# A change to a kernel

A Trainium2 kernel in raw Bass. Each change is traced through the code before it is run; then its result is given, and at the end why.

## The inputs

From the reference program:

~~~python
kernel_name = 'mk_adaln_ffn_d4_seqx_r4_2f38bd'
~~~

The reference program's inputs, by name, type and shape:

~~~text
x: float32 [32, 64, 1024]
cond_128: float32 [32, 128]
fside_S_0: float32 [64]
L0_cond_W0: float32 [128, 128]
L0_cond_b0: float32 [128]
L0_cond_W1: float32 [128, 128]
L0_cond_b1: float32 [128]
L0_cond_W2: float32 [128, 8]
L0_cond_b2: float32 [8]
L0_cond_weight: float32 [8, 64, 64, 1]
L0_cond_bias_k: float32 [8, 64]
L0_ffn_route_w: float32 [8, 1024]
L0_ffn_A: float32 [8, 16, 1024]
L0_ffn_Bw: float32 [8, 1024, 16]
L1_cond_weight: float32 [64, 16, 9]
L1_cond_c_weight: float32 [64, 128]
L1_ffn_weight: float32 [1024, 1024]
L1_ffn_bias: float32 [1024]
L2_cond_weight: float32 [64, 16, 9]
L2_cond_c_weight: float32 [64, 128]
L2_ffn_base_w: float32 [1024, 1024]
L2_ffn_base_b: float32 [1024]
L2_ffn_A: float32 [64, 1024]
L2_ffn_B: float32 [16, 1024, 64]
L2_ffn_router_w: float32 [16, 1024]
L3_cond_W0: float32 [128, 128]
L3_cond_b0: float32 [128]
L3_cond_W1: float32 [128, 128]
L3_cond_b1: float32 [128]
L3_cond_W2: float32 [128, 8]
L3_cond_b2: float32 [8]
L3_cond_weight: float32 [8, 64, 64, 1]
L3_cond_bias_k: float32 [8, 64]
L3_ffn_gate_w: float32 [1024, 8]
L3_ffn_up_w: float32 [1024, 2048]
L3_ffn_down_w: float32 [2048, 1024]
L3_ffn_fc1_w: float32 [1024, 512]
L3_ffn_fc2_w: float32 [512, 1024]
L3_ffn_expert_w: float32 [512, 512]
L3_ffn_ln_gamma: float32 [1024]
L3_ffn_ln_beta: float32 [1024]
~~~

## The kernel

This version passes the check below. Parts that the changes do not touch are left out, as marked.

~~~python
from contextlib import ExitStack
import concourse.bass as bass
from concourse import mybir
F32 = mybir.dt.float32
F32R = mybir.dt.float32r
ALU = mybir.AluOpType
ACT = mybir.ActivationFunctionType
AX = mybir.AxisListType
P = 128
BATCH, CH, D = 32, 64, 1024
NT = BATCH * CH // P
KC = D // P
HALF = D // 2
# ... lines 14 to 25 left out
LN_EPS = 1e-5
BIG = 3.0e38
PACK = [("cT", BATCH), ("w0_0", P), ("w0_1", P), ("w1_0", P), ("w1_1", P), ("w2_0", NK), ("w2_1", NK), ("b0_0", 1), ("b0_1", 1),
        ("b1_0", 1), ("b1_1", 1), ("cw", 2 * CH)]
KR = BATCH + NK
SMALL = D
BF16, I32 = mybir.dt.bfloat16, mybir.dt.int32
PAIRS = 2 * NT * P
NEXP = PAIRS // P + E2 - 1
NGRP = -(-NEXP // 4)
RW = R2 + 1
LOWER, UPPER = 18368, 83904
TABLES = 161728
# ... lines 39 to 47 stand in the diff
        if at > origin:
            room.enter_context(nc.sbuf_tensor("below_" + name, [P, (at - origin) // 4], F32))
        return room.enter_context(nc.sbuf_tensor(name, shape, dt))
class Scope:
    def __init__(self, nc, ctx):
        self.nc, self.ctx, self.owned = nc, ctx, []
    def sb(self, name, shape, dt=F32):
        return self.ctx.enter_context(self.nc.sbuf_tensor(name, shape, dt))
    def split(self, name, shape):
        return self.sb(name + "_hi", shape, F32R), self.sb(name + "_lo", shape, F32R)
    def banks(self, name, n):
        return [self.ctx.enter_context(self.nc.psum_tensor(f"{name}{i}", [P, HALF], F32)) for i in range(n)]
    def semaphore(self, name):
# ... lines 61 to 81 left out
def split_small(dve, order, at, both, half, high, low):
    dve.tensor_scalar(high, both, 4097.0, None, ALU.mult).then_inc(order, 1)
    dve.wait_ge(order, at + 1)
    dve.tensor_tensor(low, high, both, ALU.subtract).then_inc(order, 1)
    dve.wait_ge(order, at + 2)
    dve.tensor_tensor(high, high, low, ALU.subtract).then_inc(order, 1)
    dve.wait_ge(order, at + 3)
    dve.tensor_tensor(low, both, high, ALU.subtract).then_inc(order, 1)
    dve.wait_ge(order, at + 4)
    return at + 4
def exact_quotients(dve, order, at, out, den, tmp, n):
# ... lines 93 to 101 left out
    at = split_small(dve, order, at + 3, both, n, high, low)
# ... lines 103 to 117 left out
    dve.tensor_tensor(out, q, r, ALU.subtract).then_inc(order, 1)
# ... lines 119 to 130 left out
def first_buffers(nc):
    def at(name, address, shape, dt=F32):
        return place(nc, UPPER, name, address, shape, dt)
# ... lines 134 to 146 left out
    names["xT"] = [at(f"xT{i}", address, [P, KC, P]) for i, address in enumerate((182208, 194496))]
    names["X"], names["Xs"] = [at(n, address, [P, 2 * GROUPS, P]) for n, address in (("X3", 194496), ("Xs3", 198592))]
# ... lines 149 to 152 left out
def phase_first(nc, K, A, SC):
    with ExitStack() as ctx:
# ... lines 155 to 172 left out
        po = s_.banks("po", 2)
        pv = s_.banks("pv", 2)
        in_mm, mid_mm = (pm, pv[0]), (po[0], po[1])
# ... lines 176 to 193 left out
        def _(sp):
# ... lines 195 to 210 left out
            for s in range(NT + 1):
                if s < NT:
                    sp.wait_ge(x1_made, 2 * (s + 1))
                    sp.dma_start(SC["x1"][s], x[:, s, :]).then_inc(x1_stored[s % 4], 16)
                    for c in SPLIT_AT.get(s, ()):
# ... lines 216 to 218 left out
                if t >= 0:
# ... lines 220 to 222 left out
                    elif t == XS - 1:
# ... lines 224 to 265 left out
        def _(pe):
# ... lines 267 to 339 left out
            for c in range(8):
                if c >= 2:
                    pe.wait_ge(agg_out, c - 1)
                pe.matmul(po[c % 2][0:2 * BATCH, :], attT[:], kern[:, c * HALF:(c + 1) * HALF], start=True, stop=True).then_inc(agg_mm, 1)
# ... lines 344 to 353 left out
            for s in range(NT + LAG0):
# ... lines 355 to 373 left out
                for c in SPLIT_AT.get(s, ()):
                    weight(c)
                if 0 <= s - 1 < NT:
# ... lines 377 to 379 left out
                    for i in range(2):
                        if s >= 2:
                            pe.wait_ge(x1_made, 2 * (s - 2) + i + 1)
                        pe.matmul(po[i][:], whT[:], wb[:, i * HALF:(i + 1) * HALF], start=True, stop=True).then_inc(o_mm, 1)
# ... lines 384 to 389 left out
        def _(act):
            def turned_x(t):
                for i in range(2):
# ... lines 393 to 395 left out
                    act.copy(xT[turning(t)][:, 4 * i:4 * i + 4, :], pt[i][:].rearrange("k (p o) -> k p o", p=4)).then_inc(xT_made, 1)
            def head_out(t):
# ... lines 398 to 400 left out
                act.copy(hp[:, t % SLOTS, :], ph[:, 0:P + E0]).then_inc(hp_made, 1)
# ... lines 402 to 420 left out
            act.copy(attT[:], pv[0][0:KR, 0:2 * BATCH]).then_inc(att_turned, 1)
            head_out(2)
            turned_x(3)
            for c in range(8):
                act.wait_ge(agg_mm, c + 1)
                act.copy(agg[:, c * HALF:(c + 1) * HALF], po[c % 2][0:2 * BATCH, :]).then_inc(agg_out, 1)
# ... lines 427 to 430 left out
            for s in range(NT + LAG0 - 1):
# ... lines 432 to 443 left out
                for c in SPLIT_AT.get(s, ()):
                    for i in range(2):
                        act.wait_ge(turned, 2 * c + i + 1)
                        act.copy(K["cbT"][:, 4 * i:4 * i + 4, c * P:(c + 1) * P],
                                 pt[i][:].rearrange("p (k o) -> p k o", k=4)).then_inc(taken, 1)
                if s < NT:
# ... lines 450 to 452 left out
                    act.copy(whT[:], pm[:, 2 * P:3 * P]).then_inc(whT_made, 1)
                t = {NT - 1: NT - 2, NT + 1: NT - 1}.get(s)
# ... lines 455 to 459 left out
        def _(dve):
# ... lines 461 to 471 left out
            def weight_round(c):
                dve.tensor_scalar(raw[:, c, :], raw[:, c, :], quo[:, c:c + 1], ROUND, ALU.mult, ALU.add).then_inc(w_step, 1)
                dve.wait_ge(w_step, W0 + QUOTS + c + 2)
                dve.tensor_scalar(raw[:, c, :], raw[:, c, :], ROUND, None, ALU.subtract).then_inc(rounded, 1)
# ... lines 476 to 495 left out
            dve.tensor_tensor(lg[:], lg[:], m2[:].unsqueeze(2).to_broadcast([BATCH, 2, NK]), ALU.subtract).then_inc(mlp_step, 1)
# ... lines 497 to 520 left out
            for s in range(NT + LAG0):
# ... lines 522 to 555 left out
                if 0 <= s - 1 < NT:
                    slot = x[:, s - 1, :]
                    for i in range(2):
                        dve.wait_ge(o_mm, 2 * (s - 1) + i + 1)
                        half = slice(i * HALF, (i + 1) * HALF)
                        dve.tensor_tensor(slot[:, half], po[i][:], slot[:, half], ALU.add).then_inc(x1_made, 1)
# ... lines 562 to 568 left out
        last = pe.matmul(cols, xs[:, b * GROUPS + g, :], taps[1][:, g, :], start=False, stop=True)
    return last
def load_windows(sp, dram, t, dst, sem, parts=range(KC)):
# ... lines 572 to 574 left out
def shift_windows(act, xs, x, sem):
    act.copy(xs[0:CH, :, 0:P - 1], x[0:CH, :, 1:P]).then_inc(sem, 1)
    act.copy(xs[CH:P, :, 1:P], x[CH:P, :, 0:P - 1]).then_inc(sem, 1)
# ... lines 578 to 629 left out
def phase_l1(nc, K, A, SC, s_, buf, ahead):
# ... lines 631 to 648 left out
    group_of = [g for g, (t0, n) in enumerate(GROUPED) for _ in range(n)]
# ... lines 650 to 710 left out
    def gpsimd(pool):
# ... lines 712 to 714 left out
        for s in range(NT):
            pool.wait_ge(x1_loaded[s % 2], 16 * (s // 2 + 1))
            pool.tensor_tensor(x1[:, s % 2, :], x1[:, s % 2, :], bias[:], ALU.add).then_inc(xb, 1)
            if s == NT - 1:
                ahead["y2_low"](pool)
            k = s - LATE
            if 0 <= k < KC:
                pool.wait_ge(base_rounded, k + 1)
                pool.wait_ge(z_lo, KC + k + 1)
                pool.tensor_tensor(base_lo[:, k, :], stage[:], base_hi[:, k, :].bitcast(F32), ALU.subtract).then_inc(base_rest, 1)
    def scalar(act):
        def high(t):
# ... lines 727 to 729 left out
            act.copy(z[t][0][:], y[:, t, :, :]).then_inc(z_hi, 1)
# ... lines 731 to 738 left out
        def latent_out(n):
# ... lines 740 to 742 left out
            act.copy(gout[:, n % 2, :], pg[n % 2][:]).then_inc(g_out, 1)
# ... lines 744 to 757 left out
        for s in range(NT):
# ... lines 759 to 783 left out
            if 0 <= k < KC:
                act.wait_ge(base_loaded, 16 * (k + 1))
                act.wait_ge(z_lo, k + 1)
                act.copy(base_hi[:, k, :], stage[:]).then_inc(base_rounded, 1)
# ... lines 788 to 791 left out
            if s == NT - 2:
                act.wait_ge(peaked, PEAKS * len(GROUPED))
                ahead["y2_high"](act)
            if s - LAG - 2 >= 0:
                ahead["router_out"](act, s - LAG - 2)
    def vector(dve):
# ... lines 798 to 830 left out
        def round_(t0, n):
            dve.wait_ge(scaled, t0 + n)
            for p in range(KC):
                part = y[:, t0:t0 + n, p, :]
                dve.tensor_scalar(part, part, shift[:, p:p + 1], shift[:, p:p + 1], ALU.add, ALU.subtract).then_inc(rounded, 1)
        def low(t):
# ... lines 837 to 840 left out
            dve.tensor_tensor(z[t][1][:], y[:, t, :, :], z[t][0][:].bitcast(F32), ALU.subtract).then_inc(z_lo, 1)
# ... lines 842 to 920 left out
    def tensor(pe):
# ... lines 922 to 937 left out
        def product(t, h):
            if t >= 1:
                pe.wait_ge(x2_part, 2 * (t - 1) + h + 1)
            for k in range(KC):
                last = split_product(pe, pf[h][:], [v[:, k, :] for v in z[t]],
                                     [K["cbT"][:, k, h * HALF:(h + 1) * HALF]], k == 0, k == KC - 1)
            last.then_inc(f_mm, 1)
        def latent(a, b):
            for unit in range(a, b):
                n, l = unit // NLAT, unit % NLAT
                k = LATENT[n]
                chunk, at = [(K["fcA"], 0), (K["fcB"], 4), (K["fcC"], 6)][0 if k < 4 else 1 if k < 6 else 2]
# ... lines 950 to 953 left out
                last = pe.matmul(pg[n % 2][:], chunk[:, l, (k - at) * P:(k - at + 1) * P], K["exp"][:, l, :],
# ... lines 955 to 1002 left out
def l2_buffers(nc, s_):
    def at(name, address, shape, dt=F32):
        return place(nc, UPPER, name, address, shape, dt)
    def both(name, address, shape, apart):
        return [at(f"{name}_{part}", address + i * apart, shape, F32R) for i, part in enumerate(("hi", "lo"))]
# ... lines 1008 to 1010 left out
    names["y2s"] = both("l2_y2s", 149440, [P, D], 4 * D)
# ... lines 1012 to 1015 left out
    names["below"], names["every"] = [at(n, TABLES + 3584 + 256 * i, [P, P], BF16) for i, n in enumerate(("ranks_below", "ranks_every"))]
    names["pos"] = at("pair_pos", TABLES + 3584, [P, 2 * NT], I32)
    names["G"], names["Gd"] = at("pair_rows", slot(8), [P, 3, 4, RW]), at("pair_twice", slot(7), [P, 2, 4, 2, R2])
    names["res"] = at("router_res", LAST, [P, NT, R2])
    names["brow_raw"], names["brow"] = at("l2_bias_raw", slot(4), [BR, D]), at("l2_bias", slot(4), [BR, D], F32R)
    names["bias_tmp"] = at("l2_bias_row", slot(3), [BR, D])
    names["val"] = at("pair_val", slot(9), [P, 2 * NT, RW])
    free = slot(9) + 8 * NT * RW
# ... lines 1024 to 1027 left out
        size = 1
        for n in shape[1:]:
            size *= n
        free += -(-size * (2 if dt == BF16 else 4) // 64) * 64
    assert free <= slot(13), free
    names["compare"] = at("route_compare", slot(9) + 8 * NT * RW, [P, 48, E2])
    names["prod"] = at("route_prod", slot(9) + 8 * NT * RW + 4 * NT * E2, [P, 2, NT, E2])
    free = 223168
    for name, n in (("m", NT), ("kmax", NT), ("m2", NT), ("e2", NT), ("z", NT), ("tot", NT), ("w", 2 * NT),
                    ("tiles", 2 * E2), ("scan1", 2 * E2), ("scan2", 2 * E2)):
        names[name] = at("route_" + name, free, [P, n])
        free += 4 * n
    assert free <= LAST, free
    names["expert_of"], names["ids"] = at("expert_of", 223168, [P, 48], I32), at("pair_ids", 223360, [P, 48], I32)
# ... lines 1042 to 1051 stand in the diff
    return names
def l3_low_buffers(nc):
    names, free = {}, LOWER
    names["dn"], names["hid"] = [[], []], []
    for v in range(2):
        for i in range(2):
            names["dn"][v].append([place(nc, LOWER, f"down{v}{i}_{part}", free + 4 * D * n, [P, D], F32R)
                                   for n, part in enumerate(("hi", "lo"))])
            free += 8 * D
    for v in range(2):
        names["hid"].append([place(nc, LOWER, f"hid{v}_{part}", free + 8 * D * n, [P, 2, NT // 2 * P], F32R)
                             for n, part in enumerate(("hi", "lo"))])
        free += 16 * D
    return names
def l3_buffers(nc, s_):
    def at(name, address, shape, dt=F32):
        return place(nc, UPPER, name, address, shape, dt)
    names = {}
    names["up"] = [[at(f"up{i}_{part}", address + 4 * D * n, [P, D], F32R) for n, part in enumerate(("hi", "lo"))]
                   for i, address in enumerate((149440, slot(2)))]
    names["raw"] = [at("raw0", 157632, [P, D]), at("raw1", slot(4), [P, D])]
    names["scratch"] = at("scratch", TABLES, [P, D])
    names["x3b"], names["act_f"] = at("l3_x3b", slot(0), [P, 2, D]), at("hidden", slot(5), [P, 2, HALF])
    names["acc"] = at("acc", slot(6), [P, NT // 2, D])
# ... lines 1076 to 1087 left out
def phase_l2(nc, K, A, SC, s_, buf, first, prior):
    B, B_raw, y2s, y2, war, blank, lg, below, every, pos, expert_of, ids, G, Gd, res, brow, brow_raw, bias_tmp, val, taken, pick = [buf[n] for n in (
        "B B_raw y2s y2 war blank lg below every pos expert_of ids G Gd res brow brow_raw bias_tmp val taken pick").split()]
    half_tmp, rT, eo, x3, d, mats, bias3, y3, y3h, y, y_raw, ea, tr, po = [buf[n] for n in (
        "half_tmp rT eo x3 d mats bias3 y3 y3h y y_raw ea tr po").split()]
    ge, key, lg2, ex, posf, steps, count, steps_int, pair_int, compare, prod = [buf[n] for n in (
        "ge key lg2 ex posf steps count steps_int pair_int compare prod").split()]
    m, kmax, m2, e2, z, tot, w, tiles, scan1, scan2 = [buf[n] for n in "m kmax m2 e2 z tot w tiles scan1 scan2".split()]
    base = K["l2_base"]
    mats_src = SC["mats"][1].rearrange("(t b) (i o) -> t b i o", b=2, i=CH)
    bias3_rows = SC["bias3"].rearrange("b o -> (b o)")
    ranks = tr[1]
    po = [po[0:2], po[2:4]]
# ... lines 1101 to 1106 stand in the diff
    G_loaded, B_loaded = s_.slot_sems("pair_loaded", 3), s_.slot_sems("l2_B_loaded", 4)
    (war_loaded, tables_step, blank_stored, r_mm, routed_out, y2_hi, y2_lo, base_mm, x3p_made, bias_zeroed, bias_loaded, bias_hi, bias_lo,
     ones_cut, gate_hi, gate_lo, ids_made, route, exps, rank_mm, val_stored, B_top, B_half, B_rest) = s_.sems(
        "l2_war_loaded route_tables blank_stored router_mm router_out y2_hi y2_lo base_mm x3_base l2_bias_zeroed l2_bias_loaded l2_bias_hi "
        "l2_bias_lo ones_cut gate_hi gate_lo pair_ids route_step exp_done rank_mm pairs_stored l2_B_top l2_B_half l2_B_rest")
    (row_ids, twice, tr_mm, r_hi, r_lo, eo_mm, eo_act, eo_dve, mats_zeroed, d_first, x3_made, y_mm, y3_made, y3_hi, y3_lo) = s_.sems(
        "row_ids pair_twice pair_turned rT_hi rT_lo expert_mm expert_out_act expert_out_dve mats3_zeroed delta_first x3_made y3_mm y3_made "
        "y3_hi y3_lo")
    def chunk(c):
        return slice(c * HALF, (c + 1) * HALF)
    def rows_of(g):
        return min(4, NEXP - 4 * g)
    def load_war(act):
        act.dma_start(war[:], A["l2_war"]).then_inc(war_loaded, 16)
    def load_first_y2(act):
        for c in range(2):
            act.dma_start(y2[:, chunk(c)], tile_of(SC["y2T"], 0)[:, chunk(c)]).then_inc(y_loaded[c], 16)
    def first_y2_high(act):
        for c in range(2):
            act.wait_ge(y_loaded[c], 16)
            act.copy(y2s[0][:, chunk(c)], y2[:, chunk(c)]).then_inc(y2_hi, 1)
    def first_y2_low(pool):
        for c in range(2):
            pool.wait_ge(y2_hi, c + 1)
            pool.tensor_tensor(y2s[1][:, chunk(c)], y2[:, chunk(c)], y2s[0][:, chunk(c)].bitcast(F32), ALU.subtract).then_inc(y2_lo, 1)
# ... lines 1132 to 1145 left out
        if t >= 2:
            pe.wait_ge(routed_out, 2 * (t - 1))
        for k in range(KC):
            last = pe.matmul(ea[t % 2][:, 0:R2 + E2], prior["y2"][:, t % 2, k, :], war[:, k, :], start=k == 0, stop=k == KC - 1)
        last.then_inc(r_mm, 1)
    def router_out(act, t):
        act.wait_ge(r_mm, t + 1)
        if t == 0:
            act.wait_ge(blank_stored, 16)
            for stored in K["g_stored"]:
                act.wait_ge(stored, 16 * KC // 2)
        act.copy(lg[:, t, :], ea[t % 2][:, R2:R2 + E2]).then_inc(routed_out, 1)
        act.copy(res[:, t, :], ea[t % 2][:, 0:R2]).then_inc(routed_out, 1)
# ... lines 1159 to 1164 stand in the diff
        def x3_in(t):
            if t >= 4:
                sp.wait_ge(x3_loaded[t % 4], 16 * (t // 4))
            sp.dma_start(x3[t][:], tile_of(SC["x2"], t)).then_inc(x3_loaded[t % 4], 16)
        def x3_again(t):
            old = X3_BEFORE[t]
            sp.wait_ge(x3b_stored[old % 4], 16 * (old // 4 + 1))
            sp.wait_ge(y_mm, 2 * (old + 1))
            x3_in(t)
        def y2_in(t, c):
            sp.wait_ge(prior["y2_stored"][t % 2], 16 * (t // 2 + 1))
            sp.wait_ge(y2_lo, 2 * (t - 1) + c + 1)
            sp.dma_start(y2[:, chunk(c)], tile_of(SC["y2T"], t)[:, chunk(c)]).then_inc(y_loaded[c], 16)
# ... lines 1178 to 1185 left out
        def deltas_in(t):
            if t >= 2:
                sp.wait_ge(x3_made, t - 1)
# ... lines 1189 to 1193 left out
        for row in (brow_raw[0:1, :], brow_raw[BR - 1:BR, :], bias_tmp[BR - 1:BR, :]):
            sp.dma_start(row, A["L2_ffn_base_b"].partition_broadcast(1)).then_inc(bias_loaded, 16)
        y2_in(1, 0)
        y2_in(1, 1)
        x3_in(0)
        prior["store_y2"](sp, NT - 2)
        sp.wait_ge(bias_lo, 1)
        x3_in(1)
        y2_in(2, 0)
# ... lines 1203 to 1207 left out
        x3_in(2)
        prior["store_y2"](sp, NT - 1)
        x3_in(3)
        B_in(1)
        sp.wait_ge(prior["conv_done"], 2 * (NT - 1))
        x3_in(4)
        y2_in(2, 1)
        B_in(2)
        x3_in(5)
        y2_in(3, 0)
        B_in(3)
        y2_in(3, 1)
        B_in(4)
        y2_in(4, 0)
        B_in(5)
        y2_in(4, 1)
        B_in(6)
        y2_in(5, 0)
        B_in(7)
        y2_in(5, 1)
        y2_in(6, 0)
        y2_in(6, 1)
        for stored in prior["y2_stored"]:
            sp.wait_ge(stored, 16 * NT // 2)
        sp.wait_ge(r_mm, NT)
        sp.wait_ge(val_stored, 16 * 2 * NT)
        for g in range(3):
            rows_in(g)
        sp.wait_ge(B_rest, E2)
        x3_in(6)
# ... lines 1238 to 1266 stand in the diff
        first["raw"](sp, 1)
    def gpsimd(pool):
        pool.wait_ge(prior["base_rest"], KC)
        pool.memset(brow_raw[:], 0.0).then_inc(bias_zeroed, 1)
        pool.wait_ge(prior["conv_done"], 2 * NT)
        pool.wait_ge(prior["y2_made"], 2 * NT)
        pool.iota(pair_int[:], [[P, 2 * NT]], base=0, channel_multiplier=1).then_inc(ids_made, 1)
        pool.iota(steps_int[:], [[1, 48]], base=0, channel_multiplier=0).then_inc(ids_made, 1)
        pool.wait_ge(ids_made, 2)
        pool.tensor_copy(val[:, :, R2], pair_int[:]).then_inc(ids_made, 1)
        pool.tensor_copy(steps[:], steps_int[:]).then_inc(ids_made, 1)
        pool.wait_ge(ids_made, 4)
        pool.wait_ge(blank_stored, 16)
# ... lines 1280 to 1287 left out
            pool.wait_ge(eo_dve, i + 1)
            pool.indirect_dma_start(SC["eo"], bass.IndirectOffsetOnAxis(ap=ids[:, i:i + 1], axis=0), eo[i % 4][:], None,
                                    bounds_check=PAIRS - 1, oob_is_err=False).then_inc(eo_stored[i % 4], 16)
        for s in range(9):
            for t in mixed_tiles(s):
                pool.wait_ge(x3_made, t + 1)
                pool.wait_ge(x3p_made, 2 * (t + 1))
                pool.dma_start(tile_of(SC["x3b"], t), x3[t][:]).then_inc(x3b_stored[t % 4], 16)
            for t in mixed_tiles(s):
                if t >= NT // 2:
                    n = t - NT // 2
                    pool.wait_ge(y3_hi, t + 1)
                    pool.dma_start(SC["y3"][0][:, :, n * P:(n + 1) * P],
# ... lines 1301 to 1307 stand in the diff
            act.wait_ge(base_mm, 2 * (t - 1) + c + 1)
            act.copy(y2s[0][:, chunk(c)], y2[:, chunk(c)]).then_inc(y2_hi, 1)
        def B_split(e):
            if e == 0:
                act.wait_ge(prior["y2_made"], 2 * NT)
            if e % 4 == 0:
                act.wait_ge(B_loaded[e // 4], 32)
            if e:
                act.wait_ge(B_rest, e)
            act.copy(half_tmp[R2:P, :], B_raw[R2:P, e, :]).then_inc(B_half, 1)
            act.copy(B[0:R2, e, :], B_raw[0:R2, e, :]).then_inc(B_top, 1)
        def pair_rows_twice(g):
            n = rows_of(g)
            act.wait_ge(G_loaded[g % 3], 16 * (g // 3 + 1))
            if g >= 2:
                act.wait_ge(tr_mm, g - 1)
            act.copy(Gd[:, g % 2, 0:n, :, :], G[:, g % 3, 0:n, 0:R2].unsqueeze(2).to_broadcast([P, n, 2, R2])).then_inc(twice, 1)
        def r_high(g):
            n = rows_of(g) * P
            act.wait_ge(tr_mm, g + 1)
            if g >= 2:
                act.wait_ge(eo_mm, 8 * (g - 1))
            act.copy(rT[g % 2][0][:, 0:n], tr[g % 2][:, 0:n]).then_inc(r_hi, 1)
        def expert_out(i):
            act.wait_ge(eo_mm, 2 * i + 1)
            if i >= 4:
                act.wait_ge(eo_stored[i % 4], 16 * (i // 4))
            act.copy(eo[i % 4][:, 0:HALF], out_banks[i % 2][0][:]).then_inc(eo_act, 1)
# ... lines 1336 to 1344 left out
        act.copy(K["gate_s"][:, :, 0, :], K["gate"][:]).then_inc(gate_hi, 1)
        act.copy(K["ones_r"][:], K["ones"][:]).then_inc(ones_cut, 1)
# ... lines 1347 to 1350 left out
        act.copy(brow[:], brow_raw[:]).then_inc(bias_hi, 1)
        prior["shift_tile"](act, NT - 1)
        y2_high(1, 0)
# ... lines 1354 to 1360 left out
        y2_high(1, 1)
        y2_high(2, 0)
        for n in range(8):
            B_split(2 * n)
            B_split(2 * n + 1)
            y2_high((n + 5) // 2, (n + 5) % 2)
        y2_high(6, 1)
        pair_rows_twice(0)
        pair_rows_twice(1)
        r_high(0)
        y2_high(7, 0)
        for g in range(NGRP):
            if g + 1 < NGRP:
                r_high(g + 1)
            for n in range(rows_of(g)):
# ... lines 1376 to 1391 stand in the diff
                    if t == NT // 2 - 1:
                        act.wait_ge(x3b_stored[1], 16 * 2)
                        act.wait_ge(x3b_stored[2], 16 * 2)
                    cols = slice(t * P, (t + 1) * P)
                    act.copy(y[0][:, :, cols], y_raw[:, :, cols]).then_inc(y3_hi, 1)
# ... lines 1397 to 1408 stand in the diff
    def vector(dve):
        def y2_low(t, c):
            dve.wait_ge(y2_hi, 2 * t + c + 1)
            dve.tensor_tensor(y2s[1][:, chunk(c)], y2[:, chunk(c)], y2s[0][:, chunk(c)].bitcast(F32), ALU.subtract).then_inc(y2_lo, 1)
# ... lines 1413 to 1422 stand in the diff
        def spread(small):
            return small.unsqueeze(2).to_broadcast([P, NT, E2])
        desc = K["desc"][:].unsqueeze(1).to_broadcast([P, NT, E2])
        pad, own = slice(0, E2), slice(E2, 2 * E2)
        def choose():
            dve.wait_ge(routed_out, 2 * NT)
            dve.memset(taken[:, NT, :], 0.0).then_inc(route, 1)
            dve.tensor_reduce(m[:].unsqueeze(2), lg[:], AX.X, ALU.max).then_inc(route, 1)
            dve.wait_ge(route, 2)
            dve.tensor_tensor(ge[:], lg[:], spread(m[:]), ALU.is_ge).then_inc(route, 1)
            dve.tensor_tensor(ex[:], lg[:], spread(m[:]), ALU.subtract).then_inc(route, 1)
            dve.wait_ge(route, 3)
            dve.tensor_tensor(key[:], ge[:], desc, ALU.mult).then_inc(route, 1)
# ... lines 1436 to 1445 left out
            dve.tensor_tensor(e2[:], m2[:], m[:], ALU.subtract).then_inc(route, 1)
# ... lines 1447 to 1473 left out
        def rank():
            for n, t in enumerate((tiles, scan1, scan2)):
# ... lines 1476 to 1479 left out
            dve.tensor_scalar(tiles[:, own], tiles[:, own], ROUND, ROUND, ALU.add, ALU.subtract).then_inc(route, 1)
# ... lines 1481 to 1489 left out
            dve.tensor_tensor(tiles[:, pad], scan2[:, own], tiles[:, own], ALU.subtract).then_inc(route, 1)
# ... lines 1491 to 1508 left out
            dve.tensor_scalar(expert_of[:], count[:], E2 - 1.0, float(D), ALU.min, ALU.mult).then_inc(route, 1)
        def row_numbers(g):
            n = rows_of(g)
            dve.wait_ge(G_loaded[g % 3], 16 * (g // 3 + 1))
            dve.tensor_copy(ids[:, 4 * g:4 * g + n], G[:, g % 3, 0:n, R2]).then_inc(row_ids, 1)
        def r_low(g):
            n = rows_of(g) * P
            dve.wait_ge(r_hi, g + 1)
            dve.tensor_tensor(rT[g % 2][1][:, 0:n], tr[g % 2][:, 0:n], rT[g % 2][0][:, 0:n].bitcast(F32), ALU.subtract).then_inc(r_lo, 1)
        def expert_out(i):
            dve.wait_ge(eo_mm, 2 * i + 2)
            if i >= 4:
                dve.wait_ge(eo_stored[i % 4], 16 * (i // 4))
# ... lines 1522 to 1531 stand in the diff
        def y3_out(t):
# ... lines 1533 to 1553 stand in the diff
        dve.tensor_tensor(K["gate_s"][:, :, 1, :], K["gate"][:], K["gate_s"][:, :, 0, :].bitcast(F32), ALU.subtract).then_inc(gate_lo, 1)
        dve.wait_ge(gate_lo, 1)
        dve.tensor_tensor(K["gate"][0:2 * EG, 0, :], K["ident"][0:2 * EG, 0:EG], K["ident"][0:2 * EG, EG:2 * EG], ALU.add).then_inc(gate_lo, 1)
        dve.wait_ge(gate_lo, 2)
        prior["conv_out"](dve, NT - 2)
        dve.wait_ge(bias_hi, 1)
        dve.tensor_tensor(brow[BR - 1:BR, :], bias_tmp[BR - 1:BR, :], brow[BR - 1:BR, :].bitcast(F32), ALU.subtract).then_inc(bias_lo, 1)
        y2_low(1, 0)
        prior["conv_out"](dve, NT - 1)
        choose()
        y2_low(1, 1)
        base_out(0)
        weigh()
        y2_low(2, 0)
# ... lines 1568 to 1571 left out
        y2_low(2, 1)
        base_out(1)
        experts_of_tiles()
        for n in range(1, 8):
            B_low(2 * n)
            B_low(2 * n + 1)
            y2_low((n + 5) // 2, (n + 5) % 2)
            if n % 2 == 0:
                base_out(n // 2 + 1)
        dve.memset(mats[:], 0.0).then_inc(mats_zeroed, 1)
        y2_low(6, 1)
        base_out(5)
        row_numbers(0)
        row_numbers(1)
        r_low(0)
        y2_low(7, 0)
        for g in range(NGRP):
            if g + 1 < NGRP:
                r_low(g + 1)
            for n in range(rows_of(g)):
# ... lines 1592 to 1607 stand in the diff
                y3_low(t)
# ... lines 1609 to 1626 stand in the diff
        def base_bias(t):
            if t == 0:
# ... lines 1629 to 1635 stand in the diff
            for k in range(4 * c, 4 * c + 4):
                for h in range(2):
                    last = base_part(t, k, h)
            if c:
                base_bias(t)
            else:
                last.then_inc(base_mm, 1)
        def rank_pairs():
            pe.wait_ge(route, R1A)
            pe.wait_ge(prior["scaled"], NT)
            flat = taken[:].rearrange("p t e -> p (t e)")
            pe.matmul(ranks[:, 0:(NT + 1) * E2], below[:], flat, start=True, stop=False)
            for n in range(1, NT + 1):
                last = pe.matmul(ranks[:, n * E2:(NT + 1) * E2], every[:], flat[:, 0:(NT + 1 - n) * E2], start=False, stop=n == NT)
            last.then_inc(rank_mm, 1)
        def turn_rows(g):
            pe.wait_ge(twice, g + 1)
            if g >= 2:
                pe.wait_ge(r_lo, g - 1)
            elif g == 1:
# ... lines 1656 to 1658 left out
            last.then_inc(tr_mm, 1)
        def expert_tile(i):
            g, n = i // 4, i % 4
            if n == 0:
                pe.wait_ge(r_lo, g + 1)
# ... lines 1664 to 1667 left out
            for h in range(2):
# ... lines 1669 to 1671 left out
                last.then_inc(eo_mm, 1)
        def mix(t):
            pe.wait_ge(x3_made, t + 1)
            pe.wait_ge(x3p_made, 2 * (t + 1))
# ... lines 1676 to 1681 left out
            for h in range(2):
                for c in range(4):
                    last = pe.matmul(py[t % 2][h][:, c * P:(c + 1) * P], x3[t][:, (4 * h + c) * P:(4 * h + c + 1) * P],
# ... lines 1685 to 1687 left out
        base_chunk(0, 0)
# ... lines 1689 to 1693 left out
        base_chunk(0, 1)
        base_chunk(1, 0)
        rank_pairs()
        base_chunk(1, 1)
        for t in range(2, 6):
            base_chunk(t, 0)
            base_chunk(t, 1)
        base_chunk(6, 0)
        turn_rows(0)
        pe.wait_ge(B_top, E2)
        pe.wait_ge(B_rest, E2)
        pe.wait_ge(route, R2A + 4)
        pe.wait_ge(x3p_made, 2 * 6)
        pe.wait_ge(routed_out, 2 * NT)
        for g in range(NGRP):
            if g + 1 < NGRP:
# ... lines 1710 to 1724 stand in the diff
                x3b_stored=x3b_stored, x3p_made=x3p_made, y3_made=y3_made,
                ahead=dict(war=load_war, y2_load=load_first_y2, y2_high=first_y2_high, y2_low=first_y2_low, tables=make_tables,
                           router=router, router_out=router_out, r_mm=r_mm))
def split_product(pe, out, lhs, rhs, first, last):
    pairs = [(0, 0)] + [(0, 1)] * (len(rhs) > 1) + [(1, 0)] * (len(lhs) > 1)
    for n, (a, b) in enumerate(pairs):
        mm = pe.matmul(out, lhs[a], rhs[b], start=first and n == 0, stop=last and n == len(pairs) - 1)
    return mm
def phase_l3(nc, K, A, SC, out, s_, buf, prior):
    HT = NT // 2
    TOK = HT * P
    NB = TOK // HALF
    dn, hid, scratch, logits, top, gate_sum, sums, up, raw, acc, x3b, act_f, gamma, pu_all, pd = [buf[n] for n in (
# ... lines 1738 to 1740 left out
    y_ready, y3_stored, x3b_stored, x3p_made, y3_made = [prior[n] for n in (
        "y_ready y3_stored x3b_stored x3p_made y3_made").split()]
# ... lines 1743 to 1757 left out
    def mixed_stored(eng):
        for sem in x3b_stored:
            eng.wait_ge(sem, 16 * NT // 4)
        for sem in y3_stored:
            eng.wait_ge(sem, 32 * NT // 4)
    def first_up_hi(act, i):
        act.wait_ge(up_loaded[i], 16)
        act.copy(up[i][0][:], raw[i][:]).then_inc(up_hi, 1)
    def first_up_lo(dve, i):
        dve.wait_ge(up_hi, i + 1)
        dve.tensor_tensor(up[i][1][:], raw[i][:], up[i][0][:].bitcast(F32), ALU.subtract).then_inc(up_lo, 1)
# ... lines 1769 to 1787 left out
    def sync(sp):
# ... lines 1789 to 1798 left out
        for half in range(2):
            for r in range(2):
                pair(NPAIR * half + r, r, r, False, asked=half == 0 and r == 0)
            if half == 0:
                sp.wait_ge(y3_stored[1], 32 * NT // 4)
# ... lines 1804 to 1809 left out
    def gpsimd(pool):
        def load_y(g):
            for sem in y3_stored:
                pool.wait_ge(sem, 32 * NT // 4)
            for n in range(NB):
                pool.wait_ge(up_mm, Q * (g + 1) - NB + 1 + n)
                for part in range(2):
                    cols = slice(n * HALF, (n + 1) * HALF)
                    pool.dma_start(y[part][:, :, cols], SC["y3"][part][:, :, cols]).then_inc(y_loaded[n], 16)
        def add_beta(half):
            for sem in x3b_stored:
# ... lines 1821 to 1823 left out
        def body(g, u, use, half, front, back, lat=False, lat_back=False, first=False, end=False):
# ... lines 1825 to 1831 left out
            if front:
                for i in range(2):
                    pool.wait_ge(dn_hi, 2 * g + i + 1)
                    pool.tensor_tensor(dn[u][i][1][:], raw[i][:], dn[u][i][0][:].bitcast(F32), ALU.subtract).then_inc(dn_lo, 1)
# ... lines 1836 to 1839 left out
    def scalar(act):
        def up_part(g, i):
            act.wait_ge(up_loaded[i], 16 * (g + 1))
            act.wait_ge(up_mm, Q * g + (ORDER.index(NB * i + NB - 1 if i else 1) + 1 if isinstance(g, int) and g == 1 else NB * (i + 1)))
            act.copy(up[i][0][:], raw[i][:]).then_inc(up_hi, 1)
        def dn_part(u, use, i):
            act.wait_ge(dn_loaded[u][i], 16 * use)
            act.copy(dn[u][i][0][:], raw[i][:]).then_inc(dn_hi, 1)
# ... lines 1848 to 1863 left out
        def body(g, u, use, half, front, back, lat=False, lat_back=False, first=False, end=False):
# ... lines 1865 to 1874 left out
            if opening:
                act.wait_ge(x3b_stored[0], 16 * 4)
                act.wait_ge(y3_made, 2 * NT)
            def turn_gate(n):
# ... lines 1879 to 1881 left out
                act.copy(gT[:, n * HALF:(n + 1) * HALF], pd[n][0][0:2 * EG, :]).then_inc(gT_made, 1)
# ... lines 1883 to 1885 left out
            for k, q in enumerate(ORDER if opening else range(Q)):
# ... lines 1887 to 1892 left out
                if lat:
                    act.copy(hid[u][0][:, i, cols], pu[q]).then_inc(h_hi, 1)
                else:
# ... lines 1896 to 1901 left out
                    act.copy(hid[u][0][:, i, cols], act_f[:, k % 2, :]).then_inc(h_hi, 1)
# ... lines 1903 to 1911 left out
    def vector(dve):
        def up_rest(g, i):
            dve.wait_ge(up_hi, 2 * g + i + 1)
            dve.tensor_tensor(up[i][1][:], raw[i][:], up[i][0][:].bitcast(F32), ALU.subtract).then_inc(up_lo, 1)
        first_up_lo(dve, 1)
        def add(g, t, half, lat_back, first, end):
            dve.wait_ge(dn_mm, HT * g + 2 * (t + 1) if end else HT * (g + 1) + t + 1)
            T = HT * half + t
            for h in range(2):
                part, bank = acc[:, t, h * HALF:(h + 1) * HALF], pd[t % 2][h][:]
                if first:
                    last = dve.tensor_copy(part, bank)
                elif lat_back:
                    last = dve.scalar_tensor_tensor(out=part, in0=bank, scalar=gate_sum[:, T:T + 1], in1=part,
                                                    op0=ALU.mult, op1=ALU.add,
                                                    accum_out=sums[:, T, h:h + 1] if end else None)
                else:
                    last = dve.tensor_tensor(part, bank, part, ALU.add)
# ... lines 1930 to 1946 left out
        def gate_top(half):
            dve.wait_ge(g_turned, half + 1)
            if half == 0:
                dve.wait_ge(y3_stored[1], 32 * NT // 4)
# ... lines 1951 to 1958 left out
        def body(g, u, use, half, front, back, lat=False, lat_back=False, first=False, end=False):
# ... lines 1960 to 1974 left out
            elif first:
                mixed_stored(dve)
            opening = isinstance(g, int) and g == 0
            for k, q in enumerate(ORDER if opening else range(Q)):
                if front:
                    i, cols = q // NB, slice((q % NB) * HALF, (q % NB + 1) * HALF)
                    dve.wait_ge(h_hi, Q * g + k + 1)
                    dve.tensor_tensor(hid[u][1][:, i, cols], pu[q] if lat else act_f[:, k % 2, :],
                                      hid[u][0][:, i, cols].bitcast(F32), ALU.subtract).then_inc(h_lo, 1)
# ... lines 1984 to 1993 left out
    def tensor(pe):
# ... lines 1995 to 1999 left out
        def upward(g, q, half):
# ... lines 2001 to 2004 left out
            for k in range(KC):
                last = split_product(pe, pu[q], [w[:, k * P:(k + 1) * P] for w in up[i]],
                                     [v[:, k, n * HALF:(n + 1) * HALF] for v in y], k == 0, k == KC - 1)
            last.then_inc(up_mm, 1)
        def downward(g, u, t):
# ... lines 2010 to 2014 left out
            for h in range(2):
                for i in range(2):
                    last = split_product(pe, pd[t % 2][h][:], [w[:, i, t * P:(t + 1) * P] for w in hid[v]],
                                         [w[:, h * HALF:(h + 1) * HALF] for w in dn[v][i]], i == 0, i == 1)
            last.then_inc(dn_mm, 1)
        def downward_both(g, t):
# ... lines 2021 to 2027 left out
            for h in range(2):
                for n in range(4):
                    v, i = n // 2, n % 2
                    last = split_product(pe, pd[t % 2][h][:], [w[:, i, t * P:(t + 1) * P] for w in hid[v]],
                                         [w[:, h * HALF:(h + 1) * HALF] for w in dn[v][i]], n == 0, n == 3)
            last.then_inc(dn_mm, 2)
        def body(g, u, use, half, front, back, lat=False, lat_back=False, first=False, end=False):
# ... lines 2035 to 2054 left out
            if isinstance(g, int) and g == 0:
                pe.wait_ge(x3p_made, 2 * NT)
# ... lines 2057 to 2065 left out
            elif isinstance(g, int) and g % NPAIR == 0 and front:
# ... lines 2067 to 2075 left out
            elif not end:
# ... lines 2077 to 2085 left out
def build(nc, A, out):
    SC = {}
    for name, shape in (("bias3", (BATCH, CH)), ("g", (NLAT, P, KC, P)), ("x1", (NT, P, D)), ("x2", (NT, P, D)),
                        ("y2T", (NT, P, D)), ("x3b", (NT, P, D))):
        SC[name] = nc.dram_tensor("scratch_" + name, shape, F32).ap()
    SC["ctx"] = [nc.dram_tensor(f"scratch_ctx{i}", (BATCH, CH), F32).ap() for i in range(2)]
    SC["mats"] = [nc.dram_tensor(f"scratch_mats{i}", (BATCH, CH * CH), F32).ap() for i in range(2)]
    SC["y3"] = [nc.dram_tensor(f"scratch_y3_{part}", (P, KC, NT // 2 * P), F32).ap() for part in ("hi", "lo")]
    SC["pairs"] = nc.dram_tensor("scratch_pairs", ((NEXP + 1) * P, RW), F32).ap()
    SC["eo"] = nc.dram_tensor("scratch_expert_out", (PAIRS, D), F32).ap()
    SC["g2"] = SC["g"].rearrange("c p k j -> c p (k j)")
    with ExitStack() as ctx:
        s = Scope(nc, ctx)
        K = dict(ident=s.sb("ident", [P, P]))
        with ExitStack() as shared:
            K["ones"] = Scope(nc, shared).sb("ones", [P, P])
        K["ones_r"], K["desc"], K["gate"] = s.sb("ones_r", [P, P], F32R), s.sb("desc", [P, E2]), s.sb("gate", [P, KC, EG])
# ... lines 2103 to 2125 left out
        z_one = [place(nc, UPPER, f"z_one_{part}", 194496 + 4 * D * i, [P, KC, P], F32R) for i, part in enumerate(("hi", "lo"))]
# ... lines 2127 to 2168 left out
def lay_out(i):
# ... lines 2170 to 2181 left out
    for n, L in enumerate("03"):
# ... lines 2183 to 2200 left out
    for n, L in enumerate("12"):
        w = np.asarray(i[f"L{L}_cond_weight"]).reshape(GROUPS, GI, GI, TAPS).transpose(3, 2, 0, 1)
        for p in range(KC):
            for q in range(KC):
                for part, k in enumerate((p - q + PAD, p - q + PAD + (KC if p < PAD else -KC))):
# ... lines 2206 to 2236 left out
~~~

## The check

Each version is built for the chip and then run in the instruction-level simulator with its race detector on. The run must end, and the outputs must be finite and agree with the reference within bounds. A version can fail by a data race, a semaphore race, a deadlock, NaN or inf, wrong values, a read of memory that it has not written, or a refusal by the build. The simulator fills memory that was never written with NaN and refuses most reads of bytes that still belong to an earlier tile.

## Change 1, to the kernel above

~~~diff
--- before.py
+++ after.py
@@ -39,9 +39,9 @@
 LAST = 224096
 def slot(n):
     return 165824 + 4 * D * n
-X3_AT = [2, 3, 5, 6, 0, 1, 13, 7, 8, 2, 3, 6, 5, 0, 8, 6]
-X3_BEFORE = {9: 0, 10: 1, 11: 3, 12: 2, 13: 4, 14: 8, 15: 11}
-X3_STEP = {1: (9, 10), 2: (11, 12), 3: (13,), 5: (14,), 6: (15,)}
+X3_AT = [2, 3, 5, 6, 0, 1, 13, None, 8, 7, 3, 6, 5, 0, 8, 6]
+X3_BEFORE = {10: 1, 11: 3, 12: 2, 13: 4, 14: 8, 15: 11}
+X3_STEP = {1: (10,), 2: (11, 12), 3: (13,), 5: (14,), 6: (15,)}
 BR = 33
 def place(nc, origin, name, at, shape, dt=F32):
     with ExitStack() as room:
@@ -1042,10 +1042,10 @@
     names["half_tmp"] = at("l2_B_half", slot(13), [P, D], F32R)
     names["rT"] = [both(f"pair_rT{i}", (LAST, TABLES)[i], [P, HALF], 4 * HALF) for i in range(2)]
     names["eo"] = [at(f"expert_out{i}", slot(9 + i), [P, D]) for i in range(4)]
-    names["x3"] = [at(f"l2_x3_{t}", slot(n), [P, D]) for t, n in enumerate(X3_AT)]
+    names["x3"] = [at(f"l2_x3_{t}", LAST if n is None else slot(n), [P, D]) for t, n in enumerate(X3_AT)]
     names["d"] = [[at(f"delta{u}{j}", slot(9 + 2 * u + j), [P, D]) for j in range(2)] for u in range(2)]
     names["mats"], names["bias3"] = at("mats3", 228288, [P, 2, P]), at("l2_bias3", TABLES, [P, 2, P])
-    names["y3"] = [at("l2_y3_0", slot(7), [P, D]), at("l2_y3_1", LAST, [P, D])]
+    names["y3"] = [at(f"l2_y3_{i}", address, [P, D]) for i, address in enumerate((slot(2), slot(7), LAST))]
     names["y3h"] = [at("l2_y3h_0", slot(1), [P, D], F32R), at("l2_y3h_1", slot(13), [P, D], F32R)]
     names["y"], names["y_raw"] = both("y3", UPPER, [P, KC, D], 4 * KC * D), at("y3_raw", UPPER + 4 * KC * D, [P, KC, D])
     names["ea"], names["tr"], names["po"] = s_.banks("l2_ea", 2), s_.banks("l2_tr", 2), s_.banks("l2_po", 4)
@@ -1101,6 +1101,7 @@
     out_banks = [ea, po[1]]
     py = [ea, tr]
     R1A, R1B, R2A = 15, 23, 36
+    INSIDE = 7
     mats_loaded, bias3_loaded, d_loaded, y3_stored, y_ready, y_loaded = [s_.slot_sems(n) for n in (
         "mats3_loaded bias3_loaded delta_loaded y3_stored y_ready l2_y_loaded").split()]
     x3_loaded, x3b_stored, eo_stored = s_.slot_sems("l2_x3_loaded", 4), s_.slot_sems("x3b_stored", 4), s_.slot_sems("expert_stored", 4)
@@ -1159,6 +1160,10 @@
     def all_expert_rows(eng):
         for b, sem in enumerate(eo_stored):
             eng.wait_ge(sem, 16 * len(range(b, NEXP, 4)))
+    def bank(t):
+        return t % 2 if t <= INSIDE - 1 else (t + 1) % 2
+    def y3_place(t):
+        return 2 if t % 2 else int(t > NT // 2)
     def mixed_tiles(s):
         return (2 * s - 2, 2 * s - 1) if s else ()
     def sync(sp):
@@ -1238,29 +1243,36 @@
         y2_in(7, 0)
         for g in range(3, NGRP):
             rows_in(g)
-            if g == 6:
-                y2_in(7, 1)
-        y2_in(8, 0)
-        sp.wait_ge(tr_mm, NGRP)
-        x3_in(7)
+            if g == 3:
+                y2_in(INSIDE, 1)
+            if g == 7:
+                y2_in(INSIDE + 1, 0)
+            if g == 9:
+                y2_in(INSIDE + 1, 1)
         sp.wait_ge(twice, NGRP)
         sp.wait_ge(row_ids, NGRP)
         x3_in(8)
+        sp.wait_ge(eo_mm, 8 * (NGRP - 1))
+        sp.wait_ge(r_lo, NGRP - 1)
+        x3_in(7)
+        sp.wait_ge(tr_mm, NGRP)
+        x3_in(9)
+        y2_in(INSIDE + 2, 0)
         all_expert_rows(sp)
         deltas_in(0)
         deltas_in(1)
-        y2_in(8, 1)
+        y2_in(INSIDE + 2, 1)
         for s in range(9):
-            if 9 + s < NT:
-                y2_in(9 + s, 0)
-            elif 9 + s == NT:
+            if 10 + s < NT:
+                y2_in(10 + s, 0)
+            elif 10 + s == NT:
                 sp.wait_ge(y2_lo, 2 * NT)
                 first["raw"](sp, 0)
             for t in mixed_tiles(s):
                 if t + 2 < NT:
                     deltas_in(t + 2)
-            if 9 + s < NT:
-                y2_in(9 + s, 1)
+            if 10 + s < NT:
+                y2_in(10 + s, 1)
             for t in X3_STEP.get(s, ()):
                 x3_again(t)
         sp.wait_ge(base_mm, 2 * NT)
@@ -1301,7 +1313,7 @@
                                    y3h[t % 2][:].bitcast(F32).rearrange("p (k j) -> p k j", k=KC)).then_inc(y3_stored[t % 2], 16)
                     pool.wait_ge(y3_lo, n + 1)
                     pool.dma_start(SC["y3"][1][:, :, n * P:(n + 1) * P],
-                                   y3[t % 2][:].rearrange("p (k j) -> p k j", k=KC)).then_inc(y3_stored[t % 2], 16)
+                                   y3[y3_place(t)][:].rearrange("p (k j) -> p k j", k=KC)).then_inc(y3_stored[t % 2], 16)
     def scalar(act):
         def y2_high(t, c):
             act.wait_ge(y_loaded[c], 16 * (t + 1))
@@ -1376,16 +1388,19 @@
                 expert_out(4 * g + n)
                 if n == 1 and g + 2 < NGRP:
                     pair_rows_twice(g + 2)
-            if g == 9:
-                y2_high(7, 1)
+            if g == 4:
+                y2_high(INSIDE, 1)
+            if g == 8:
+                y2_high(INSIDE + 1, 0)
+        y2_high(INSIDE + 1, 1)
         act.wait_ge(eo_mm, 2 * NEXP)
         act.wait_ge(mats_zeroed, 1)
         mats_in(0)
         mats_in(1)
         for s in range(9):
-            if 8 + s < NT:
-                y2_high(8 + s, 0)
-                y2_high(8 + s, 1)
+            if 9 + s < NT:
+                y2_high(9 + s, 0)
+                y2_high(9 + s, 1)
             for t in mixed_tiles(s):
                 act.wait_ge(y3_made, 2 * (t + 1))
                 if t < NT // 2:
@@ -1397,12 +1412,12 @@
                 else:
                     if t >= NT // 2 + 2:
                         act.wait_ge(y3_stored[t % 2], 32 * ((t - NT // 2) // 2))
-                    act.copy(y3h[t % 2][:], y3[t % 2][:]).then_inc(y3_hi, 1)
+                    act.copy(y3h[t % 2][:], y3[y3_place(t)][:]).then_inc(y3_hi, 1)
                 if t + 2 < NT:
                     mats_in(t + 2)
         act.wait_ge(base_mm, 2 * NT)
         first["up_hi"](act, 0)
-        act.wait_ge(x3b_stored[1], 16 * 3)
+        act.wait_ge(y3_stored[0], 32)
         act.wait_ge(x3b_stored[2], 16 * 3)
         act.wait_ge(y_mm, 2 * 11)
         first["up_hi"](act, 1)
@@ -1413,10 +1428,8 @@
         def base_out(t):
             dve.wait_ge(x3_loaded[t % 4], 16 * (t // 4 + 1))
             dve.wait_ge(base_mm, 2 * (t + 1))
-            if t == NT - 1:
-                dve.wait_ge(x3_made, NT)
             for h in range(2):
-                dve.tensor_tensor(x3[t][:, chunk(h)], po[t % 2][h][:], x3[t][:, chunk(h)], ALU.add).then_inc(x3p_made, 1)
+                dve.tensor_tensor(x3[t][:, chunk(h)], po[bank(t)][h][:], x3[t][:, chunk(h)], ALU.add).then_inc(x3p_made, 1)
         def B_low(e):
             dve.wait_ge(B_half, e + 1)
             dve.tensor_tensor(B[R2:P, e, :], B_raw[R2:P, e, :], half_tmp[R2:P, :].bitcast(F32), ALU.subtract).then_inc(B_rest, 1)
@@ -1522,10 +1535,7 @@
             dve.tensor_copy(eo[i % 4][:, HALF:D], out_banks[i % 2][1][:]).then_inc(eo_dve, 1)
         def add_deltas(t):
             dve.wait_ge(d_loaded[t % 2], 32 * (t // 2 + 1))
-            if t == NT - 1:
-                dve.wait_ge(x3_loaded[t % 4], 16 * (t // 4 + 1))
-            else:
-                dve.wait_ge(x3p_made, 2 * (t + 1))
+            dve.wait_ge(x3p_made, 2 * (t + 1))
             dve.tensor_tensor(x3[t][:], x3[t][:], d[t % 2][0][:], ALU.add).then_inc(d_first, 1)
             dve.wait_ge(d_first, t + 1)
             dve.tensor_tensor(x3[t][:], x3[t][:], d[t % 2][1][:], ALU.add).then_inc(x3_made, 1)
@@ -1533,21 +1543,22 @@
             dve.wait_ge(bias3_loaded[t % 2], 16 * (t // 2 + 1))
             if t >= NT // 2 + 2:
                 dve.wait_ge(y3_stored[t % 2], 32 * ((t - NT // 2) // 2))
-            elif t == NT // 2:
-                dve.wait_ge(x3b_stored[3], 16 * 2)
+            old = {NT // 2: 0, NT // 2 + 1: 7, NT // 2 + 2: 9}.get(t)
+            if old is not None:
+                dve.wait_ge(x3b_stored[old % 4], 16 * (old // 4 + 1))
             for h in range(2):
                 dve.wait_ge(y_mm, 2 * t + h + 1)
                 if t < NT // 2:
                     out = y_raw[:, 4 * h:4 * h + 4, t * P:(t + 1) * P]
                 else:
-                    out = y3[t % 2][:, chunk(h)].rearrange("p (c k) -> p c k", c=4)
+                    out = y3[y3_place(t)][:, chunk(h)].rearrange("p (c k) -> p c k", c=4)
                 dve.tensor_tensor(out, py[t % 2][h][:].rearrange("p (c k) -> p c k", c=4),
                                   bias3[:, t % 2, :].unsqueeze(1).to_broadcast([P, 4, P]), ALU.add).then_inc(y3_made, 1)
         def y3_low(t):
             cols = slice(t * P, (t + 1) * P)
             dve.wait_ge(y3_hi, t + 1)
             if t >= NT // 2:
-                dve.tensor_tensor(y3[t % 2][:], y3[t % 2][:], y3h[t % 2][:].bitcast(F32), ALU.subtract).then_inc(y3_lo, 1)
+                dve.tensor_tensor(y3[y3_place(t)][:], y3[y3_place(t)][:], y3h[t % 2][:].bitcast(F32), ALU.subtract).then_inc(y3_lo, 1)
                 return
             dve.tensor_tensor(y[1][:, :, cols], y_raw[:, :, cols], y[0][:, :, cols].bitcast(F32), ALU.subtract).then_inc(y_ready[t // 4], 1)
         dve.wait_ge(gate_hi, 1)
@@ -1592,16 +1603,22 @@
                 expert_out(4 * g + n)
                 if n == 1 and g + 2 < NGRP:
                     row_numbers(g + 2)
-            if g == 9:
-                base_out(6)
-                y2_low(7, 1)
+                if n == 1 and g == 4:
+                    base_out(INSIDE - 1)
+            if g == 4:
+                y2_low(INSIDE, 1)
+            if g == 8:
+                y2_low(INSIDE + 1, 0)
+        y2_low(INSIDE + 1, 1)
+        base_out(INSIDE)
         for s in range(9):
             for t in mixed_tiles(s):
                 add_deltas(t)
+            if 9 + s < NT:
+                y2_low(9 + s, 0)
+                y2_low(9 + s, 1)
             if 8 + s < NT:
-                y2_low(8 + s, 0)
-                y2_low(8 + s, 1)
-            base_out(7 + s)
+                base_out(8 + s)
             for t in mixed_tiles(s):
                 y3_out(t)
             for t in mixed_tiles(s):
@@ -1609,18 +1626,18 @@
         first["up_lo"](dve, 0)
     def tensor(pe):
         def base_part(t, k, h):
-            return split_product(pe, po[t % 2][h][:], [v[:, k * P:(k + 1) * P] for v in y2s],
+            return split_product(pe, po[bank(t)][h][:], [v[:, k * P:(k + 1) * P] for v in y2s],
                                  [v[:, k, chunk(h)] for v in base], k == 0, False)
         def base_start(t, c):
             if c == 0:
                 if t >= 2:
-                    pe.wait_ge(x3p_made, 2 * (t - 1))
+                    pe.wait_ge(x3p_made, 2 * (t if t == INSIDE else t - 1))
                 elif t == 1:
                     pe.wait_ge(prior["y2_made"], 2 * NT)
                 else:
                     pe.wait_ge(prior["x2_part"], 2 * NT)
                     pe.wait_ge(prior["base_rest"], KC)
-                if t == 7:
+                if t == INSIDE + 1:
                     pe.wait_ge(eo_act, NEXP - 1)
                     pe.wait_ge(eo_dve, NEXP - 1)
             pe.wait_ge(y2_lo, 2 * t + c + 1)
@@ -1629,7 +1646,7 @@
                 pe.wait_ge(bias_lo, 1)
                 pe.wait_ge(ones_cut, 1)
             for h in range(2):
-                last = pe.matmul(po[t % 2][h][:], K["ones_r"][0:BR, :], brow[:, chunk(h)], start=False, stop=True)
+                last = pe.matmul(po[bank(t)][h][:], K["ones_r"][0:BR, :], brow[:, chunk(h)], start=False, stop=True)
             last.then_inc(base_mm, 1)
         def base_chunk(t, c):
             base_start(t, c)
@@ -1710,15 +1727,19 @@
                 turn_rows(g + 1)
             for n in range(rows_of(g)):
                 expert_tile(4 * g + n)
-            if g == 0:
-                base_start(6, 1)
-            if g < 8:
-                base_part(6, 4 + g // 2, g % 2)
-            if g == 8:
-                base_bias(6)
+            t, k = (INSIDE - 1, 4 + g) if g < 4 else (INSIDE, g - 4)
+            if k % 4 == 0:
+                base_start(t, k // 4)
+            for h in range(2):
+                last = base_part(t, k, h)
+            if k == 7:
+                base_bias(t)
+            elif k == 3:
+                last.then_inc(base_mm, 1)
         for s in range(9):
-            base_chunk(7 + s, 0)
-            base_chunk(7 + s, 1)
+            if 8 + s < NT:
+                base_chunk(8 + s, 0)
+                base_chunk(8 + s, 1)
             for t in mixed_tiles(s):
                 mix(t)
     return dict(sync=sync, gpsimd=gpsimd, scalar=scalar, vector=vector, tensor=tensor, y_ready=y_ready, y3_stored=y3_stored,
~~~

### Trace

1. The diff, in order.
- X3_AT/X3_BEFORE/X3_STEP: x3[7] moves from slot(7) to LAST, and x3[9] from slot(2) to slot(7). x3[9] is no longer a reload at s=1.
- y3 becomes three buffers: slot(2), slot(7), LAST.
- New `INSIDE`, `bank(t)`, `y3_place(t)`.
- sync: y2 loads run one tile earlier; x3_in 7 and 9 are re-placed with new waits.
- gpsimd: the low y3 store uses y3_place.
- scalar: y2_high is re-placed, the y3h source changes, and the wait before `up_hi(1)` changes.
- vector: bank(t); the t=15 special cases are removed; y3_out waits change; y2_low, base_out(6) and base_out(7) are re-placed.
- tensor: bank(t), base_start waits, all of base tile 7 inside the expert loop, loop tail 8+s.

2. Sizes. B_split runs e=0..15, so E2=16, NEXP=32+15=47 and NGRP=12, with rows_of(11)=3. In the PE loop g=0..3 gives (6, k=4..7) and g=4..11 gives (7, k=0..7). That covers both tiles exactly; base_chunk(6,0) has already done k=0..3 of tile 6.

3. PSUM banks. bank(6)=0, bank(7)=0, bank(8)=1, bank(9)=0. `out_banks = [ea, po[1]]`, so experts hold po[1] and base 6 and 7 share po[0]. Is tile 6 read before tile 7 starts? base_start(7,0) waits x3p_made 2*7=14, which is base_out(6). Tile 8 in po[1]: the last odd expert is 45, and eo_act and eo_dve must reach 46, so it has been copied out. Tile 9 waits 16 = base_out(7); tile 10 waits 18 = base_out(8). Each previous reader of a bank is covered.

4. Can base_start(7,0) deadlock at g=4? It follows expert tiles 16..19 on PE. DVE runs base_out(6) at g=4, n=1, after expert_out(17), needing eo_mm 36 (already issued by PE), base_mm 14 (base_bias(6) at PE g=3) and x3_loaded[2]=32 (x3_in(6), before rows_in(3)). No circle.

5. y2 chain. y2_in(7,1) needs y2_lo 14, from before the expert loop. y2_high(7,1) at ACT's end of g=4 needs base_mm 14, from PE g=3. y2_low(7,1) gives y2_lo 16, which PE base_start(7,1) needs at g=8. y2_in(8,0) needs 15, from y2_low(7,0) before the loop. y2_high(8,0) at the end of g=8 needs base_mm 15, incremented at k=3, g=7. y2_in(8,1), after rows_in(9), needs 16, from DVE g=4. y2_high(8,1) after the loop needs base_mm 16, from base_bias(7) at g=11. The y2s halves are rewritten only after the matching base_mm count, and y2_low follows through y2_hi.

6. The tail. DVE s=0: y2_low(9,*), then base_out(8). ACT y2_high(9,0) needs base_mm 17, from PE base_chunk(8,0) at s=0. PE s=1 base_chunk(9) needs x3p_made 16, from base_out(7) before DVE's tail. SP s=0 y2_in(10,0) needs y2_lo 19. Middle trip s=5: base_out(13) needs x3_again(13) of SP s=3, then y3_out(8) and y3_out(9). Last: SP s=6 waits y2_lo 32, produced by y2_low(15,1) at DVE s=6. That follows add_deltas(10) and (11), whose deltas SP issued at s=5. base_out(15) runs at s=7; x3_again(15) is at SP s=6, with old tile 11 mixed at s=6. add_deltas(15) at s=8 then finds x3p_made 32, so the removed special cases are not needed.

7. x3[7] at LAST. LAST+4096=228192, below mats at 228288. res and rT[0] lived there. res's routing consumers come before val_stored, which SP waits on before loading the rows; the weigh body is left out. rT[0] serves even g, last 10. `eo_mm, 8 * (NGRP - 1)` = 88 covers tiles 0..43, and r_lo 11 covers the DVE work of g=10, itself after r_hi. All old accesses end first.

8. x3[9] at slot(7), formerly Gd. Does PE still read Gd? `sp.wait_ge(tr_mm, NGRP)` covers every turn. x3[8] over G follows twice and row_ids at 12. The x3_loaded chain stays in order: 7 waits 16 on sem 3, 8 waits 32 on sem 0, 9 waits 32 on sem 1, and 13 later waits 48.

9. y3 places. t=8 → slot(2), old x3[0], wait x3b_stored[0]≥16. t=9 → LAST, old x3[7], wait x3b_stored[3]≥32. t=10 → slot(7), old x3[9], wait x3b_stored[1]≥48, plus y3_stored[0]≥32. t=11 waits y3_stored[1]≥32 for t=9. t=12 waits y3_stored[0]≥64 for t=10. PE's mix reads of the old x3 precede the awaited y_mm, since the Trainium skill's tensor engine page has matmuls complete in program order. Pool stores the x3b tiles before it waits on y3 within a step, so these waits do not close a cycle.

10. With x3_again(9) gone, nothing waits x3b_stored[0]≥16 before tile 4's store. Can tile 4's increments fake that count? The Trainium skill's DMA page warns that two transfers on one semaphore can meet a lower count early. The first waiter is now x3_again(13) at 32. Tile 8's store cannot exist yet, since its deltas are issued at SP s=4, after that wait; so 32 means tiles 0 and 4 are both complete. DVE's wait of 16 in y3_out(8) follows base_out(13) in the same trip, which waits x3_loaded[1]≥64, a load issued after SP saw 32. The lower wait is thus already true and ordered.

11. Handover to the next phase. up[1] covers slots 2 and 3. Slot 2 last holds y3 of t=8 only. ACT waits y3_stored[0]≥32, meaning t=8's high and low stores; t=10's y3h needs that same 32 first, so no other increment can supply it. Slot 3 keeps x3b_stored[2]≥48 and y_mm 22. raw0 still waits y2_lo 32. up[0] over y2s still waits base_mm 32.

12. Values. Base tile 7 gets k=0 with start, k=1..7, then the bias; expert groups in between use other banks. Every tile 0..15 gets one base_out and one pair of deltas.

13. Forecast: no fault stands. The riskiest new access is y3_out(8) writing slot(2) under the weakened x3b_stored[0] chain; it is closed by base_out(13)'s `dve.wait_ge(x3_loaded[t % 4], 16 * (t // 4 + 1))`. The load into LAST is closed by the eo_mm 88 wait. The version should pass.

Verdict before the run: it passes the check (chance of passing: 85 in 100).

### Result

The version passed the check. It also gave the right result on a Trainium2 chip.

## Why change 1 passed

A near version failed with a data race:

~~~text
RaceCondition: Single-core race (core 0)
WRITE(l2_x3_7) without proper synchronization with prior op READ(pair_rT0_hi) which is PE instruction #2248, but this WRITE is only synchronized with PE instructions through #2245. The current op is SDMA packets on HWDGE queue of SP (qSPDynamicHW) engines 0,1,2,3,4,5,6,7,8,9,10,11,12,13,14,15 (#396 on engine 0).
Prior Instruction I-9639 :  PE Matmult out=[dt.float32@l2_ea1_set:[[512, 128], [1, 512]]] in=[dt.float32r@l2_B_set:R[PE_tmp_9637][[16384, 128], [1, 512]], dt.float32r@pair_rT0_hi_set:[[512, 128], [1, 128]]] start_tensor_calc=True stop_tensor_calc=False tile_size=(128, 128) tile_position=(0, 0) 
[cut]
~~~

From that version to this one:

~~~diff
--- before.py
+++ after.py
@@ -1250,13 +1250,13 @@
             if g == 9:
                 y2_in(INSIDE + 1, 1)
-        sp.wait_ge(r_lo, NGRP)
-        x3_in(7)
         sp.wait_ge(twice, NGRP)
         sp.wait_ge(row_ids, NGRP)
         x3_in(8)
-        y2_in(INSIDE + 2, 0)
         sp.wait_ge(eo_mm, 8 * (NGRP - 1))
+        sp.wait_ge(r_lo, NGRP - 1)
+        x3_in(7)
         sp.wait_ge(tr_mm, NGRP)
         x3_in(9)
+        y2_in(INSIDE + 2, 0)
         all_expert_rows(sp)
         deltas_in(0)
~~~

The easiest place to break was `x3_in(7)`. `x3[7]` now lies at `LAST`, where `rT[0]` holds the turned rows of even groups, last g=10. PE reads them in expert tiles 40..43, and a DMA write must wait for those matmuls.

The near version waited only for `r_lo` 12. `r_low(11)` follows `r_high(11)`, which waits for `tr_mm` 12 and `eo_mm` 8*10 = 80. That proves tiles 0..39 and `turn_rows(11)`, which PE issues before tile 40. Nothing ordered tiles 40..43.

The message names exactly this pair: WRITE(l2_x3_7) against READ(pair_rT0_hi) by PE #2248, ordered only through #2245. The output `l2_ea1` means an even tile's second half; likely tile 40.

The passing version has `sp.wait_ge(eo_mm, 8 * (NGRP - 1))`. Each tile adds 2, so 88 is the last increment of tile 43. The TensorE page states that matmuls complete in program order, so all group-10 reads have ended. Tiles 44..46 read `rT[1]` at `TABLES`. `expert_tile(40)` itself waits `r_lo` 11, so the printed `r_lo` 11 adds nothing.

Before the change `x3[7]` was at slot(7) over `Gd`, where `tr_mm` 12 sufficed. The rule comes from the message and the code's counts.

The trace in hindsight. The forecast was right. Step 7 decided it: "88 covers tiles 0..43" recounts as 44 tiles times 2, and the last even group is 10; this is the wait the near version lacked ahead of `x3_in(7)`. Step 10's chain also recounts: `x3_again(13)` waits 32, and `base_out(13)` waits 64 before `y3_out(8)` in the same trip. Step 7 left the router users of `LAST` partly to the unprinted `weigh` body and said so; step 11 took the raw0 handover with the address of `y2` unprinted. The pass settles both doubts for the simulator, and the separate chip run gave the right result.

To carry over. When a load is moved onto a buffer that PE reads, recount whether the awaited count proves those last matmuls: here a later group's `r_lo` proved only an earlier group's matmuls, and `eo_mm` 88 covers the last ones.
